# A change to a kernel

A Trainium2 kernel in Tile. Each change is traced through the code before it is run; then its result is given, and at the end why.

## The inputs

From the reference program:

~~~python
kernel_name = 'mk_gnn_ffn_d1_gnn_r16_c94e8f'
~~~

The reference program's inputs, by name, type and shape:

~~~text
x: float32 [3125, 768]
src: int32 [50000]
dst: int32 [50000]
L0_gnn_W1: float32 [768, 768]
L0_gnn_a_src1: float32 [8, 96]
L0_gnn_a_dst1: float32 [8, 96]
L0_gnn_b1: float32 [768]
L0_gnn_W2: float32 [768, 768]
L0_gnn_a_src2: float32 [1, 768]
L0_gnn_a_dst2: float32 [1, 768]
L0_gnn_b2: float32 [768]
L0_ffn_router_w: float32 [8, 768]
L0_ffn_probe_w: float32 [24, 768]
L0_ffn_router_emb: float32 [8, 24]
L0_ffn_fatigue: float32 [8]
L0_ffn_energy: float32 [8]
L0_ffn_w_fast1: float32 [8, 768, 192]
L0_ffn_w_slow1: float32 [8, 768, 192]
L0_ffn_h_fast1: float32 [8, 768, 192]
L0_ffn_m_gate1: float32 [8]
L0_ffn_b1: float32 [8, 192]
L0_ffn_w_fast2: float32 [8, 192, 768]
L0_ffn_w_slow2: float32 [8, 192, 768]
L0_ffn_h_fast2: float32 [8, 192, 768]
L0_ffn_m_gate2: float32 [8]
L0_ffn_b2: float32 [8, 768]
~~~

## The kernel

This version passes the check below. Parts that the changes do not touch are left out, as marked.

~~~python
import math
from contextlib import ExitStack
from itertools import chain
import numpy as np
import concourse.bass as bass
import concourse.tile as tile
from concourse import mybir
F32 = mybir.dt.float32
F16 = mybir.dt.float16
I32 = mybir.dt.int32
I16 = mybir.dt.int16
AF = mybir.ActivationFunctionType
OP = mybir.AluOpType
AX = mybir.AxisListType
PSUM = bass.MemoryType.PSUM
DRAM = bass.MemoryType.DRAM
N = 3125
C = 768
E = 50000
NT = 25
NP = NT * 128
OFF = 28
EC = 391
GT = 8
NG = 49
NTL = NG * GT
# ... lines 27 to 33 left out
MT = 56
PA = 16
MA = -(-(2 * (128 * PA - OFF) - 8 * 127) // 128)
W1W = 6 * 2 * 192 + 192
W2W = 4 * C
RR = 41
def window(g):
    d = 3 + 46 * math.sqrt((g + 0.5) / NG * (1 - (g + 0.5) / NG))
    lo = max(0, OFF - 2 * math.ceil(d / 2))
# ... lines 43 to 67 left out
class K:
    pass
def build(tc, a, upto=99):
    nc = tc.nc
    V, A, T, G, SY = nc.vector, nc.scalar, nc.tensor, nc.gpsimd, nc.sync
    es = ExitStack()
    with es:
        per = es.enter_context(tc.tile_pool(name="per", bufs=1))
        dram = es.enter_context(tc.tile_pool(name="dram", bufs=1, space=DRAM))
        pstack = es.enter_context(ExitStack())
        gnn = pstack.enter_context(tc.tile_pool(name="gnn", bufs=1, side="right"))
        qstack = pstack.enter_context(ExitStack())
        g1 = qstack.enter_context(tc.tile_pool(name="g1", bufs=1, side="right"))
# ... lines 81 to 88 left out
        idh = c16[:, 0:128]
# ... lines 90 to 99 left out
        NFL = 256
        flg = per.tile([128, 2, NFL], F32)
        nflag = [0, 0]
        def flag(kind=0):
            nflag[kind] += 1
            return flg[:, kind, nflag[kind] - 1:nflag[kind]]
        idx = gnn.tile([128, NTL], I32)
        drel = gnn.tile([128, NTL], F16)
        alall = g1.tile([128, NT, 16], F32)
# ... lines 109 to 113 left out
        rwh = per.tile([128, 6, 2, RR], F16)
# ... lines 115 to 118 left out
        tab3 = dtile("tab3", [NP, C], I32)
        rf = per.tile([128, 6, RR], F32)
        lnb = gnn.tile([128, 4], F32)
        def rsqrt_steps(out, var, t, scale, eps=1e-5, top=None):
# ... lines 123 to 153 left out
        def colmax(pool, pp, out, inp, w):
            ps = pp.tile([16, 128], F32, name="misc")
# ... lines 156 to 244 left out
        with ExitStack() as p1:
            one = p1.enter_context(tc.tile_pool(name="p1c", bufs=1))
            sb = p1.enter_context(tc.tile_pool(name="p1", bufs=2))
            pp = p1.enter_context(tc.tile_pool(name="p1p", bufs=1, space=PSUM))
            def bc(t, n):
                return bass.AP(tensor=t.tensor, offset=t.offset, ap=[[0, 128], [1, n]])
            xt, XN, XH, XL, XT, PH, TB = {}, {}, {}, {}, {}, {}, {}
            def load_x(i):
                xt[i] = sb.tile([128, C], F32, name="xt", bufs=7)
                SY.dma_start(xt[i], a["x"][128 * i:128 * i + 128, :])
            mv = one.tile([128, NT, 2], F32)
            rs = one.tile([128, NT], F32)
            nm = one.tile([128, NT], F32)
            tn = one.tile([128, 3, 5], F32)
            def stats(i):
                st = sb.tile([128, 2, 6], F32, name="st")
                V.bn_stats(st[:, 0], xt[i][:, 0:384])
                V.bn_stats(st[:, 1], xt[i][:, 384:768])
                V.bn_aggr(mv[:, i], st)
            def scale(i0, i1):
# ... lines 265 to 270 left out
                XN[i] = sb.tile([128, C], F32, name="xn")
# ... lines 272 to 275 left out
                XL[i] = sb.tile([128, C], F16, name="xl")
                (V if i < 2 else G).tensor_tensor(XL[i], XN[i], XH[i], op=OP.subtract)
            def transp(i):
                XT[i] = sb.tile([128, 2, 6, 128], F16, name="xT", bufs=4)
                for hl, s in ((0, XH.pop(i)), (1, XL.pop(i))):
                    pt = pp.tile([128, 6, 128], F16, name=f"pt{hl}")
# ... lines 282 to 302 left out
            def mm(i):
                PH[i] = ph = pp.tile([128, 1024], F32, name="ph", bufs=2)
                cols = ((0, 512), (512, C + 16 if i >= VL else C))
                for k in range(6):
                    xh, xl = XT[i][:, 0, k, :], XT[i][:, 1, k, :]
# ... lines 308 to 311 left out
            def mm_v():
                PH["v"] = pv = pp.tile([128, VL, 16], F32, name="misc")
                for i in range(VL):
                    for k in range(6):
                        xh, xl = XT[i][:, 0, k, :], XT[i][:, 1, k, :]
# ... lines 317 to 341 left out
            def fin2(i):
                tb = tbs[i % 3]
                hi, lo = halves(tb)
# ... lines 345 to 467 left out
            def router_pe(s, q):
                rw, pw = RWP["w"], RWP["p"][0:24]
                ps = pp.tile([128, 512], F32, name="misc")
# ... lines 471 to 493 left out
            dst = one.tile([128, NTL], I32)
# ... lines 495 to 532 left out
            with tc.manual_schedule():
# ... lines 534 to 551 left out
                for tb in tbs:
                    hi, lo = halves(tb)
# ... lines 554 to 591 left out
                for i in range(NT + 3):
# ... lines 593 to 619 left out
                    if i + 5 < NT:
# ... lines 621 to 624 left out
                        if i + 5 == NT - 1:
                            steps.append(scale(NT - 2, NT))
# ... lines 627 to 633 left out
                    if i == 0:
                        A.activation(b1s, b1s, AF.Copy, scale=64.0)
                    for f, args in sorted(jobs.get(i, []), key=lambda x: -x[1][-1] if x[1] else 0):
# ... lines 637 to 640 left out
                V.tensor_reduce(mx[:, 0:8], alall[:, :, 0:8].rearrange("p i h -> p h i"), op=OP.max, axis=AX.X)
                V.tensor_reduce(mx[:, 8:16], alall[:, :, 0:8].rearrange("p i h -> p h i"), op=OP.min, axis=AX.X)
# ... lines 643 to 645 left out
                sp = one.tile([128, 8], F32)
                V.tensor_tensor(sp, M1[:, 0:8], M1[:, 8:16], op=OP.add)
                V.tensor_scalar(sp, sp, 64.0 * 11.0, None, op0=OP.is_gt)
                V.tensor_reduce(flag(1), sp, op=OP.add, axis=AX.X)
                alm = one.tile([128, NT, 16], F32)
                V.tensor_copy(alm[:, :, 0:8], alall[:, :, 8:16])
                V.tensor_tensor(alm[:, :, 8:16], alall[:, :, 8:16], M1[:, None, 0:8].to_broadcast([128, NT, 8]), op=OP.add)
                V.scalar_tensor_tensor(alm[:, :, 8:16], alm[:, :, 8:16], 0.2, alm[:, :, 8:16], op0=OP.mult, op1=OP.max)
                A.activation(almh[:, 0:NT, 0], alm, AF.Copy)
                V.scalar_tensor_tensor(almh[:, 0:NT, 1], alm, 1.0, almh[:, 0:NT, 0], op0=OP.mult, op1=OP.subtract,
                                       accum_out=flag())
        if "d_idx" in a:
            SY.dma_start(a["d_al"], alall)
            SY.dma_start(a["d_drel"], drel)
            SY.dma_start(a["d_flg"], flg.rearrange("p a b -> p (a b)"))
        if upto == 1:
            return
        gstack = es.enter_context(ExitStack())
        gp = gstack.enter_context(tc.tile_pool(name="gp", bufs=1))
        mid = gstack.enter_context(tc.tile_pool(name="mid", bufs=1))
        big = gp.tile([128, 8 * (W1W + W2W)], F16, name="big")
        GB = []
        for j in range(3):
            o = (j + 2) % 3 * GT * GW
            g = big[:, o:o + GT * GW].rearrange("p (t c) -> p t c", t=GT)
            G.memset(g[:, :, RW1:], 0.0)
            GB.append(g)
        w1s = big[:, 0:8 * W1W].rearrange("p (e c) -> p e c", e=8)
        w2s = big[:, 8 * W1W:].rearrange("p (e k c) -> p e k c", e=8, k=4)
        rt = mid.tile([128, NT, RR], F32)
# ... lines 676 to 678 left out
        mv2 = mid.tile([128, NT, 2], F32)
        al2 = mid.tile([128, NT, 2], F32)
        xgr = [mid.tile([128, 2 * C], F16, name=f"xg{j}") for j in range(2)]
        iota8t = mid.tile([128, 128, 8], F16)
        A.activation(iota8t, iota128[:, :, None].to_broadcast([128, 128, 8]), AF.Copy)
        on16 = mid.tile([128, 128], F16)
        G.memset(on16, 0.0)
        G.memset(on16[0:1], 16.0)
        G.memset(on16[32:33], 16.0)
# ... lines 688 to 693 left out
        done = set()
# ... lines 695 to 697 left out
        def item(f, name, need=None, xt=False):
            def g():
                f()
            g.name, g.need, g.xt = name, need, xt
            return g
        def pop(q):
            for j, f in enumerate(q):
                need, name = getattr(f, "need", None), getattr(f, "name", None)
                if getattr(f, "xt", False) and lock[0]:
                    continue
                if need is None or need in done or need[1] < 0:
                    q.pop(j)()
                    done.add(name)
                    return True
            return False
        def front(lp, pp, tab, rw, H, moving, sbufs, share=False):
# ... lines 714 to 716 left out
            def gather(b, t):
                G.indirect_dma_start(out=GB[b % 3][:, t, 0:rw].bitcast(I32), out_offset=None, in_=tab,
                                     in_offset=bass.IndirectOffsetOnAxis(ap=idx[:, GT * b + t:GT * b + t + 1], axis=0))
# ... lines 720 to 725 left out
            def tr(b):
                ps = pp.tile([128, 512], F32, name="pt")
                pt = ps.bitcast(F16)[:, 0:512].rearrange("p (j c) -> p j c", j=4)
                if share:
                    EE[b] = ps[:, 256:]
                o = OH.pop(b)
                for j in range(GT // 2):
                    T.transpose(pt[:, j, :], o[:, 2 * j:2 * j + 2, :].rearrange("p t d -> p (t d)"), idh)
                OT[b] = lp.tile([128, GT // 2, 128], F16, name="oT")
                A.activation(OT[b], pt, AF.Copy)
# ... lines 736 to 773 left out
        with ExitStack() as l1:
            lp = l1.enter_context(tc.tile_pool(name="l1", bufs=2))
            one = l1.enter_context(tc.tile_pool(name="l1c", bufs=1))
            pp = l1.enter_context(tc.tile_pool(name="l1p", bufs=1, space=PSUM))
            Y, QY, RP = {}, {}, {}
# ... lines 779 to 791 left out
            def alx(m):
                ps = pp.tile([128, 512], F32, name="e")
# ... lines 794 to 805 left out
            def smm(b, t):
                c0, c1 = window(b)
                if t == 0:
                    Y[b] = pp.tile([128, 2, 512], F32, name="Y", bufs=2)
# ... lines 810 to 825 left out
            def flip(i):
                RP[i] = pp.tile([128, 2, 512], F32, name="R")
                for h in range(H1):
                    T.transpose(RP[i][:, h // 4, 97 * (h % 4):97 * (h % 4) + 97], QY[i][:, h].rearrange("p u c -> p (u c)"),
                                idf[0:97, 0:97])
                QY.pop(i)
            bg = []
# ... lines 833 to 860 left out
            def some(n):
                while n > 0 and bg:
                    bg.pop(0)()
                    n -= 1
            with tc.manual_schedule():
# ... lines 866 to 868 left out
                for it in range(-2, NG + 1):
                    on = lambda d: 0 <= it + d < NG
                    def part(t0, t1):
                        for t in range(t0, min(t1, tiles(it))):
                            smm(it, t)
                            if on(3) and t < tiles(it + 3):
                                f.gather(it + 3, t)
# ... lines 876 to 882 left out
                    if on(1):
                        f.wb(it + 1)
                    if on(2):
                        f.oh(it + 2)
                    if on(1):
                        f.wc(it + 1)
                        f.build(it + 1, 0, 4)
                    some(1)
                    if on(0):
                        part(0, 4)
                    if on(2) and it % 2 == 0:
                        alx((it + 2) // 2)
                    if on(2):
                        f.tr(it + 2)
                    if on(-1) and it % 2 == 0 or it == NG:
                        i = (it - 1) // 2
                        flip(i)
                        pair(i)
                    if on(1):
                        f.build(it + 1, 4, 8)
                    if on(0):
                        part(4, GT)
                    some(2)
                    if on(2):
                        f.ex(it + 2)
                some(100)
            k = one.tile([128, NT, H1], F32)
            V.tensor_scalar(k, zall, 4.0, None, op0=OP.is_lt)
            V.tensor_scalar(k[:, 0], k[:, 0], vfirst, None, op0=OP.mult)
            V.tensor_scalar(k[:, NT - 1], k[:, NT - 1], vlast, None, op0=OP.mult)
            V.tensor_reduce(flag(1), k, op=OP.add, axis=AX.XY)
        if "d_al2" in a:
            SY.dma_start(a["d_al2"], al2)
            SY.dma_start(a["d_flg2"], flg.rearrange("p a b -> p (a b)"))
        if upto == 2:
            return
        def drive(gen, bg):
            def run():
                try:
                    bg[next(gen)].append(run)
                except StopIteration:
                    pass
            return run
        LS = []
        for ph in range(2):
            m = (MA, MT - MA)[ph]
            q = K()
            q.idm = mid.tile([128, m], I32, name=f"idm{ph}")
            q.idg = mid.tile([128, m], I32, name=f"idg{ph}")
            q.gs = mid.tile([128, m], F32, name=f"gs{ph}")
            q.ei = mid.tile([128, m], I32, name=f"ei{ph}")
            LS.append(q)
        def lists(one, bank, ph):
            n, m, L = (PA, NT)[ph], (MA, MT - MA)[ph], LS[ph]
# ... lines 937 to 1053 left out
            for n0 in range(0, nn, SG):
# ... lines 1055 to 1068 left out
                acc = bank()[:, 0:3 * m]
# ... lines 1070 to 1079 left out
            R = NP if ph else 128 * PA
# ... lines 1081 to 1085 left out
            V.tensor_tensor(id2[:, 0], id2[:, 0], id2[:, 1], op=OP.subtract)
            yield 3
            V.scalar_tensor_tensor(L.idm, ac[:, 0], 2048.0, id2[:, 0], op0=OP.add, op1=OP.add)
            yield 3
            V.tensor_scalar(L.idg, L.idm, R - 1, None, op0=OP.min)
            yield 3
            V.tensor_tensor(L.gs, ac[:, 1], ac[:, 2], op=OP.add)
# ... lines 1093 to 1098 stand in the diff
            pp = l2a.enter_context(tc.tile_pool(name="l2q", bufs=1, space=PSUM))
            tmp = l2a.enter_context(tc.tile_pool(name="l2t", bufs=1))
            G.memset(AL2, 0.0)
            mx = tmp.tile([128, 2], F32)
            M2 = tmp.tile([128, 2], F32)
            V.tensor_reduce(mx[:, 0:1], al2[:, :, 0], op=OP.max, axis=AX.X)
            V.tensor_reduce(mx[:, 1:2], al2[:, :, 0], op=OP.min, axis=AX.X)
# ... lines 1106 to 1108 left out
            V.tensor_scalar(flag(1), mx[:, 0:1], 64.0 * 11.0, None, op0=OP.is_gt)
            alm = tmp.tile([128, NT, 2], F32)
            ah = tmp.tile([128, NT + 1, 2, 2], F16)
            G.memset(ah[:, NT], 0.0)
            V.tensor_copy(alm[:, :, 0], al2[:, :, 1])
            V.tensor_scalar(alm[:, :, 1], al2[:, :, 1], M2[:, 0:1], None, op0=OP.add)
            V.scalar_tensor_tensor(alm[:, :, 1], alm[:, :, 1], 0.2, alm[:, :, 1], op0=OP.mult, op1=OP.max)
            V.tensor_copy(ah[:, 0:NT, 0], alm)
            V.scalar_tensor_tensor(ah[:, 0:NT, 1], alm, 1.0, ah[:, 0:NT, 0], op0=OP.mult, op1=OP.subtract,
                                   accum_out=flag())
            ps = pp.tile([128, 8, 128], F32)
            for j in range(8):
                for s in range(2):
                    T.matmul(ps[:, j, 0:4 * NT], shift[:, j, s], ah[:, s:s + NT].rearrange("p m l c -> p (m l c)"),
                             start=(s == 0), stop=(s == 1))
            for r in range(2):
                o = slice(64 * r, 64 * r + 64)
# ... lines 1126 to 1131 stand in the diff
            one = l2.enter_context(tc.tile_pool(name="l2d", bufs=1))
            w2 = one.tile([128, 6, 2, C], F16)
# ... lines 1134 to 1150 stand in the diff
            f = front(sp, pa, tab2, RW2, 1, moving2, 2, True)
            def chunk(y, k):
                return y[:, k // 4, YW * (k % 4):YW * (k % 4) + YW]
            def smm2(b, t):
                c0, c1 = window(b)
                if t == 0:
                    Y[b] = pp.tile([128, 2, 512], F32, name="Y")
                    for j in range(2):
                        T.matmul(Y[b][:, j, 0:(4, 3)[j] * YW], zero, c16[:, 0:(4, 3)[j] * YW], start=True, stop=False,
# ... lines 1160 to 1162 left out
                for k in range(6):
                    y = chunk(Y[b], k)[:, o]
# ... lines 1165 to 1167 left out
                                 skip_group_check=True)
                for l in range(2):
                    T.matmul(chunk(Y[b], 6)[:, o], ones, s[:, t, l, 0, 0:c1 - c0], start=False,
                             stop=(t == tiles(b) - 1 and l == 1), skip_group_check=True)
            bg = [[], [], [], [], [], []]
            old = {2: [], 4: []}
            NE = 8
# ... lines 1175 to 1186 stand in the diff
                    for k in range(k0, k0 + 3):
                        for j, (y, l) in enumerate(((YH[i], 0), (YH[i], 1), (YL[i], 0))):
                            for n0, n1 in ((0, 512), (512, C)):
                                T.matmul(q.ps[:, n0:n1], y[:, k, :], w2[:, k, l, n0:n1], start=(k == 0 and j == 0),
# ... lines 1191 to 1249 stand in the diff
                i, par = divmod(u, 2)
                s = slice(64 * par, 64 * par + 64)
                if par == 0:
                    YH[i] = lp.tile([128, 6, 128], F16, name="yh")
                    YL[i] = lp.tile([128, 6, 128], F16, name="yl")
                q = K()
                q.n = CY[(u + 1) % 2]
                if u < NG:
                    q.y = Y.pop(u)
                    q.n = lp.tile([128, 7, 64], F32, name="n")
                def ya(j):
                    if u < NG:
                        k0, k1 = ((0, 4), (4, 7))[j]
                        yv = q.y[:, j, 0:(k1 - k0) * YW].rearrange("p (k c) -> p k c", c=YW)
                        V.tensor_tensor(q.n[:, k0:k1], yv[:, :, 0:64], CY[(u + 1) % 2][:, k0:k1], op=OP.add)
                        A.activation(CY[u % 2][:, k0:k1, 0:YW - 64], yv[:, :, 64:], AF.Copy)
                def yb():
                    n = q.n
                    rz = lp.tile([128, 2, 64], F32, name="rz")
                    lo, hi = OFF if u == 0 else 0, N + OFF - 64 * NG if u == NG else 64
                    V.tensor_scalar(rz[:, 0], n[:, 6], 1e-30, None, op0=OP.max)
                    V.tensor_reduce(zm[:, u:u + 1], n[:, 6, lo:hi], op=OP.min, axis=AX.X)
                    V.reciprocal(rz[:, 1], rz[:, 0])
                    yn = lp.tile([128, 6, 64], F32, name="yn", bufs=1)
                    V.tensor_tensor(yn, n[:, 0:6], rz[:, 1, None, :].to_broadcast([128, 6, 64]), op=OP.mult)
                    A.activation(YH[i][:, :, s], yn, AF.Copy)
                    def low():
                        V.scalar_tensor_tensor(YL[i][:, :, s], yn, 1.0, YH[i][:, :, s], op0=OP.mult, op1=OP.subtract,
                                               accum_out=flag())
                        if par:
                            pair(i)
                    bg[1].insert(0, low)
                q.ya, q.yb = ya, yb
                return q
            q3 = one.tile([128, PA, 24], F32)
            tn3 = one.tile([128, 3, NT], F32)
            gn = route_const(mid, tn3, q3)
            def first():
                yield from route_part(one, rt, gn, tn3, q3, roh, rgt, 0, PA)
                yield from lists(one, lambda: pa.tile([128, 512], F32, name="xt"), 0)
            def load_w(*todo):
                for w, e in todo:
                    if w == 1:
                        SY.dma_start(w1s[:, e], w1d[e])
                    else:
                        SY.dma_start(w2s[:, e, 0:3], w2d[e, 0:384].rearrange("(k p) c -> p k c", p=128))
                        SY.dma_start(w2s[0:66, e, 3], w2d[e, 384:450])
            loads = {NG - 3: [(1, e) for e in range(5)],
                     NG - 2: [(1, 5), (1, 6), (1, 7), (2, 0), (2, 6), (2, 7)],
                     NG - 1: [(2, e) for e in range(1, 6)]}
            man = gstack.enter_context(ExitStack())
            man.enter_context(tc.manual_schedule())
# ... lines 1302 to 1308 stand in the diff
                        n -= 1
                def part(t0, t1):
                    for t in range(t0, t1):
                        if on(0) and t < tiles(it):
                            smm2(it, t)
                        if it >= 0 and on(3) and t < tiles(it + 3):
                            f.gather(it + 3, t)
# ... lines 1316 to 1322 stand in the diff
                part(0, 4)
# ... lines 1324 to 1331 stand in the diff
                if on(1):
                    f.wa(it + 1)
                if e:
                    e.ya(0)
                if on(1):
                    f.wb(it + 1)
                if e:
                    e.ya(1)
                if on(1):
                    f.wc(it + 1)
# ... lines 1342 to 1359 stand in the diff
                    f.tr(it + 2)
                some(1, 1)
                dv(2)
                some(1, 1)
                dv(2)
                some(1, 1)
                dv(2)
                some(5, 1)
                some(1, 1)
                dv(2)
                slot()
                for _ in range(NE):
# ... lines 1372 to 1381 stand in the diff
        if "d_rt" in a:
            SY.dma_start(a["d_rt"][:, 0:NT], rt[:, 0:NT])
            SY.dma_start(a["d_al2"], al2)
            SY.dma_start(a["d_flg2"], flg.rearrange("p a b -> p (a b)"))
        if upto == 3:
            return
        pstack.close()
        with ExitStack() as m:
# ... lines 1390 to 1410 stand in the diff
                S1[t] = sa.tile([128, W1W], F16, name="s1")
                V.tensor_copy(S1[t], w1s[:, bass.ds(REG[t], 1), :].rearrange("p a b -> p (a b)"))
            def stage2(t):
                S2[t] = sb.tile([128, 4, C], F16, name="s2", bufs=3)
# ... lines 1415 to 1432 stand in the diff
                        T.matmul(hp, xT[:, k + xl, :], s1[:, o:o + 192], start=(k == 0 and j == 0), stop=False)
                T.matmul(hp, on16, s1[:, 12 * 192:], start=False, stop=True)
            def act(t):
                rl = sb.tile([128, 192], F32, name="rl")
                A.activation(rl, HP[t][:, 0:192], AF.Relu, scale=2.0 ** -9)
                hq = sb.tile([128, 192], F32, name="hq")
                V.tensor_tensor(hq, rl, rl, op=OP.mult)
                h3 = H3[t % 2]
                A.activation(h3[:, 0:384].rearrange("p (l c) -> p l c", l=2), hq[:, None, :].to_broadcast([128, 2, 192]), AF.Copy,
                             accum_out=flag())
                G.tensor_tensor(h3[:, 384:576], hq, h3[:, 0:192], op=OP.subtract)
            def htr(t):
                ps = HP.pop(t).bitcast(F16)[:, 384:].rearrange("p (k c) -> p k c", k=5)
                for k in range(5):
                    T.transpose(ps[:, k, :], H3[t % 2][:, 128 * k:128 * k + 128], idh)
                HT[t] = sb.tile([128, 5, 128], F16, name="ht")
                A.activation(HT[t], ps, AF.Copy)
            def mm2(t):
                L, u, R = lst(t)
                y, ht, s2 = yp[:, t % 2], HT.pop(t), S2.pop(t)
                cs = ((0, 512), (512, C)) if t % 2 == 0 else ((0, 256), (256, C))
                for j, (k, w, r) in enumerate(((0, 0, 128), (1, 1, 128), (2, 2, 128), (3, 0, 128), (4, 3, 66))):
                    for n0, n1 in cs:
                        T.matmul(y[:, n0:n1], ht[0:r, k, :], s2[0:r, w, n0:n1], start=(j == 0), stop=(j == 4))
                ys = sb.tile([128, C], F32, name="ys")
# ... lines 1458 to 1463 stand in the diff
            def paced(gen):
                for k in gen:
                    yield "V", COST[k]
            CV, CA = 0.5, 0.7
            COST = {3: 0.3, 4: 0.5}
            work = paced(second())
# ... lines 1470 to 1476 stand in the diff
                while nxt[0] and (credit[nxt[0][0]] > 0 or v > 99):
                    credit[nxt[0][0]] -= nxt[0][1]
                    nxt[0] = next(work, None)
            for t in range(-5, MT):
                on = lambda d: 0 <= t + d < MT
# ... lines 1482 to 1491 stand in the diff
                more(CV)
                if on(1):
                    htr(t + 1)
                    stage2(t + 1)
# ... lines 1496 to 1501 stand in the diff
        bad = per.tile([128, 1], I32)
        with ExitStack() as m:
            one = m.enter_context(tc.tile_pool(name="fl", bufs=1))
            pp = m.enter_context(tc.tile_pool(name="flp", bufs=1, space=PSUM))
            k = one.tile([128, NFL], F32)
            V.tensor_scalar(k, flg[:, 0], -1e30, None, op0=OP.is_gt)
            V.scalar_tensor_tensor(k, flg[:, 0], 1e30, k, op0=OP.is_lt, op1=OP.mult)
            b2 = one.tile([128, 3], F32)
            V.tensor_reduce(b2[:, 0:1], k, op=OP.add, axis=AX.X)
            V.tensor_scalar(b2[:, 0:1], b2[:, 0:1], float(NFL), None, op0=OP.is_lt)
            V.tensor_reduce(b2[:, 1:2], flg[:, 1], op=OP.max, axis=AX.X)
# ... lines 1513 to 1515 left out
            ps = pp.tile([128, 1], F32)
            T.matmul(ps, ones, bh, start=True, stop=True)
            V.tensor_copy(bad, ps)
# ... lines 1519 to 1521 left out
def slow(tc, a, dram, c16, c32, rf, route, rsqrt):
    nc = tc.nc
    V, A, T, G, SY = nc.vector, nc.scalar, nc.tensor, nc.gpsimd, nc.sync
    iota128 = c16[:, 320:448]
    idf = c32[:, 0:128]
    sh = dram.tile([NP, C + 8], F32, name="sh")
    sd = dram.tile([NP, 8], F32, name="sd")
    sv = dram.tile([NP, C], F32, name="sv")
# ... lines 1530 to 1536 left out
        SY.dma_start(x, bass.AP(tensor=t.tensor, offset=t.offset, ap=[[0, 128], [1, n]]))
        return x
    def norm(sb, x, scale):
        st = sb.tile([128, 2, 6], F32, name="st")
        V.bn_stats(st[:, 0], x[:, 0:384])
        V.bn_stats(st[:, 1], x[:, 384:768])
        mv = sb.tile([128, 2], F32, name="mv")
        V.bn_aggr(mv, st)
        tn = sb.tile([128, 3, 1], F32, name="tn")
        rs = sb.tile([128, 1], F32, name="rs")
# ... lines 1547 to 1550 left out
    def transposed(sb, pp, x):
        pt = pp.tile([128, 8, 128], F32, name="pt")
        for k in range(6):
            T.transpose(pt[:, k], x[:, 128 * k:128 * k + 128], idf)
        xT = sb.tile([128, 6, 128], F32, name="xT")
        V.tensor_copy(xT, pt[:, 0:6])
        return xT
    def project(src, W, As, Ad, H, ln):
        with ExitStack() as m:
            one = m.enter_context(tc.tile_pool(name="so", bufs=1))
            sb = m.enter_context(tc.tile_pool(name="ss", bufs=1))
            pp = m.enter_context(tc.tile_pool(name="sp", bufs=1, space=PSUM))
# ... lines 1563 to 1565 left out
            with tc.For_i(0, NT, 1) as i:
# ... lines 1567 to 1569 left out
                xT = transposed(sb, pp, n)
# ... lines 1571 to 1585 left out
    def gat(H, bias, last):
        D = C // H
        with ExitStack() as m:
            one = m.enter_context(tc.tile_pool(name="so", bufs=1))
            sb = m.enter_context(tc.tile_pool(name="ss", bufs=1))
            pp = m.enter_context(tc.tile_pool(name="sp", bufs=1, space=PSUM))
# ... lines 1592 to 1596 left out
            with tc.For_i(0, NT, 1) as b:
# ... lines 1598 to 1600 left out
                with tc.For_i(0, EC, 1) as t:
# ... lines 1602 to 1611 left out
                    G.indirect_dma_start(out=g, out_offset=None, in_=sh,
                                         in_offset=bass.IndirectOffsetOnAxis(ap=ix[:, 0], axis=0))
                    dd = sb.tile([128, 8], F32, name="dd")
                    G.indirect_dma_start(out=dd, out_offset=None, in_=sd,
                                         in_offset=bass.IndirectOffsetOnAxis(ap=ix[:, 1], axis=0))
# ... lines 1617 to 1652 left out
                    ps = pp.tile([128, 1024], F32, name="ps")
# ... lines 1654 to 1684 left out
    with ExitStack() as m:
        one = m.enter_context(tc.tile_pool(name="so", bufs=1))
        sb = m.enter_context(tc.tile_pool(name="ss", bufs=1))
        pp = m.enter_context(tc.tile_pool(name="sp", bufs=1, space=PSUM))
        rf256 = one.tile([128, 6, RR], F32)
        V.tensor_scalar(rf256, rf, 256.0, None, op0=OP.mult)
        with tc.For_i(0, NT, 1) as i:
# ... lines 1692 to 1695 left out
            xT = transposed(sb, pp, n)
# ... lines 1697 to 1702 left out
        rt = one.tile([128, NT, RR], F32)
# ... lines 1704 to 1708 left out
        V.tensor_tensor(ge, ge, q, op=OP.add)
        SY.dma_start(sg.rearrange("(i p) c -> p i c", p=128), ge)
    with ExitStack() as m:
        one = m.enter_context(tc.tile_pool(name="so", bufs=1))
        sb = m.enter_context(tc.tile_pool(name="ss", bufs=1))
        pp = m.enter_context(tc.tile_pool(name="sp", bufs=1, space=PSUM))
# ... lines 1715 to 1729 left out
        with tc.For_i(0, NT, 1) as i:
# ... lines 1731 to 1737 left out
            xT = transposed(sb, pp, n)
            for e in range(8):
                hp = pp.tile([96, 2, 256], F32, name="hp")
# ... lines 1741 to 1751 left out
                yb = sb.tile([128, C], F32, name="yb")
# ... lines 1753 to 1795 left out
~~~

## The check

Each version is built for the chip and then run in the instruction-level simulator with its race detector on. The run must end, and the outputs must be finite and agree with the reference within bounds. A version can fail by a data race, a semaphore race, a deadlock, NaN or inf, wrong values, a read of memory that it has not written, or a refusal by the build. The simulator fills memory that was never written with NaN and refuses most reads of bytes that still belong to an earlier tile. Tile gives a tile its slot at its first write; tiles of one tag take their slots in the order in which the code first writes them, while other ready work may be reordered; a deadlock over slots is found when the kernel is built.

## Change 1, to the kernel above

~~~diff
--- before.py
+++ after.py
@@ -1093,6 +1093,22 @@
             yield 3
             V.tensor_scalar(L.gs, L.gs, 2.0 ** -24, None, op0=OP.mult)
             yield 3
+        XG, mpt = {}, []
+        def lst(t):
+            return (LS[0], t, 128 * PA) if t < MA else (LS[1], t - MA, NP)
+        def gather(t):
+            L, u, R = lst(t)
+            XG[t] = xgr[t % 4]
+            G.indirect_dma_start(out=XG[t].bitcast(I32), out_offset=None, in_=tab3[0:R],
+                                 in_offset=bass.IndirectOffsetOnAxis(ap=L.idg[:, u:u + 1], axis=0))
+        def flip(dst, src):
+            pt = mpt[0].tile([128, 16, 128], F16, name="pt")
+            for k in range(12):
+                T.transpose(pt[:, k + (2 if k > 5 else 0), :], src[:, 128 * k:128 * k + 128], idh)
+            A.activation(dst[:, 0:6], pt[:, 0:6], AF.Copy)
+            A.activation(dst[:, 6:12], pt[:, 8:14], AF.Copy)
+        def tr(t):
+            flip(XT[(t + 2) % 3], XG.pop(t))
         out = a["out"]
         AL2 = mid.tile([128, 8, NT, 2, 2, 2], F16)
         with ExitStack() as l2a:
@@ -1126,6 +1142,10 @@
                 A.activation(AL2[o, :, :, :, r], ps[o, :, 0:4 * NT].rearrange("p j (m l c) -> p j m l c", l=2, c=2),
                              AF.Copy)
         qstack.close()
+        hold = gstack.enter_context(tc.tile_pool(name="hold", bufs=1))
+        XB = [hold.tile([128, C], F32, name=f"xb{j}") for j in range(3)]
+        XT = [hold.tile([128, 12, 128], F16, name=f"xT{j}") for j in range(3)]
+        tails = K()
         with ExitStack() as l2:
             sp = l2.enter_context(tc.tile_pool(name="l2s", bufs=2))
             lp = l2.enter_context(tc.tile_pool(name="l2", bufs=2))
@@ -1134,17 +1154,16 @@
             b2b = one.tile([128, C], F32)
             CY = [one.tile([128, 7, 64], F32, name=f"cz{j}") for j in range(2)]
             zm = one.tile([128, NG + 1], F32)
-            rs2 = one.tile([128, NT], F32)
-            nm2 = one.tile([128, NT], F32)
             SY.dma_start(w2, w2b.rearrange("k p (l c) -> p k l c", l=2))
             t = a["b2"]
             SY.dma_start(b2b, bass.AP(tensor=t.tensor, offset=t.offset, ap=[[0, 128], [1, C]]))
             for c in CY:
                 G.memset(c, 0.0)
             pa = l2.enter_context(tc.tile_pool(name="l2p", bufs=1, space=PSUM))
-            px = l2.enter_context(tc.tile_pool(name="l2x", bufs=1, space=PSUM))
+            pxs = ExitStack()
+            px = pxs.enter_context(tc.tile_pool(name="l2x", bufs=1, space=PSUM, side="right"))
             pp = l2.enter_context(tc.tile_pool(name="l2y", bufs=2, space=PSUM))
-            Y, YH, YL, XB = {}, {}, {}, {}
+            Y, YH, YL = {}, {}, {}
             def moving2(b, j, hl):
                 jj = 4 * b + j
                 return AL2[:, jj % 8, jj // 8, hl].rearrange("p q c -> p (q c)")
@@ -1175,12 +1194,52 @@
             Q = {}
             def load_x(i):
                 if i < NT:
-                    XB[i] = lp.tile([128, C], F32, name="xb", bufs=3)
-                    SY.dma_start(XB[i], a["x"][128 * i:128 * i + 128, :])
+                    SY.dma_start(XB[i % 3], a["x"][128 * i:128 * i + 128, :])
             for i in range(3):
                 load_x(i)
+            def post(q, i, lp, sp):
+                xb, q.T = XB[i % 3], XT[i % 3]
+                def stats():
+                    st = lp.tile([128, 2, 6], F32, name="st")
+                    V.bn_stats(st[:, 0], xb[:, 0:384])
+                    V.bn_stats(st[:, 1], xb[:, 384:768])
+                    q.mv = lp.tile([128, 2], F32, name="mv")
+                    V.bn_aggr(q.mv, st)
+                def root():
+                    q.r = lp.tile([128, 4], F32, name="r")
+                    A.activation(q.r[:, 0:1], q.mv[:, 1:2], AF.Ln, bias=lnb[:, 2:3])
+                    A.activation(q.r[:, 1:2], q.r[:, 0:1], AF.Exp, bias=lnb[:, 3:4], scale=-0.5)
+                def ln():
+                    u, y, rs, nm = [q.r[:, j:j + 1] for j in range(4)]
+                    V.scalar_tensor_tensor(u, y, -0.5 / 256.0, y, op0=OP.mult, op1=OP.mult)
+                    V.scalar_tensor_tensor(u, q.mv[:, 1:2], 1e-5, u, op0=OP.add, op1=OP.mult)
+                    V.scalar_tensor_tensor(rs, u, 1.5, y, op0=OP.add, op1=OP.mult)
+                    V.scalar_tensor_tensor(nm, q.mv[:, 0:1], -1.0, rs, op0=OP.mult, op1=OP.mult)
+                    q.n = lp.tile([128, C], F32, name="xn", bufs=1)
+                    A.activation(q.n, xb, AF.Identity, scale=rs, bias=nm)
+                    q.t = sp.tile([128, 2 * C], F16, name="xr")
+                    A.activation(q.t[:, 0:C], q.n, AF.Copy)
+                def lo():
+                    V.tensor_tensor(q.t[:, C:], q.n, q.t[:, 0:C], op=OP.subtract)
+                    SY.dma_start(tab3[128 * i:128 * i + 128, :], q.t.bitcast(I32))
+                    load_x(i + 3)
+                def tr(k0):
+                    pt = q.bank().bitcast(F16)[:, 0:768].rearrange("p (k c) -> p k c", k=6)
+                    for k in range(6):
+                        T.transpose(pt[:, k, :], q.t[:, 128 * (k0 + k):128 * (k0 + k) + 128], idh)
+                    A.activation(q.T[:, k0:k0 + 6], pt, AF.Copy)
+                def rtr():
+                    r = q.bank()
+                    for k in range(6):
+                        for j, (xl, hl) in enumerate(((0, 0), (0, 1), (6, 0))):
+                            T.matmul(r[:, 0:RR], q.T[:, k + xl, :], rwh[:, k, hl], start=(k == 0 and j == 0),
+                                     stop=(k == 5 and j == 2))
+                    A.activation(rt[:, i], r[:, 0:RR], AF.Copy)
+                q.stats, q.root, q.ln, q.lo, q.tr, q.rtr = stats, root, ln, lo, tr, rtr
             def pair(i):
                 q = Q[i] = K()
+                xb = XB[i % 3]
+                G.tensor_tensor(xb, xb, b2b, op=OP.add)
                 def w2mm(k0):
                     if k0 == 0:
                         q.ps = px.tile([128, 1024], F32, name="X") if i < NT - 2 else pp.tile([128, 1024], F32, name="Y")
@@ -1191,59 +1250,32 @@
                                          stop=(k == 5 and j == 2))
                     if k0 == 0:
                         done.add(("half", i))
-                    else:
-                        bg[5].append(item(x1, ("x1", i), ("lo", i - 3)))
+                    elif i < NT - 3:
+                        bg[5].append(item(x1, ("x1", i)))
                 def x1():
-                    q.x = lp.tile([128, C], F32, name="x1", bufs=3)
+                    V.scalar_tensor_tensor(xb, q.ps[:, 0:C], 2.0 ** -14, xb, op0=OP.mult, op1=OP.add)
+                    SY.dma_start(out[128 * i:128 * i + 128, :], xb)
                     if i < NT - 3:
-                        V.tensor_tensor(XB[i], XB[i], b2b, op=OP.add)
-                    V.scalar_tensor_tensor(q.x, q.ps[:, 0:C], 2.0 ** -14, XB.pop(i), op0=OP.mult, op1=OP.add)
-                    SY.dma_start(out[128 * i:128 * i + 128, :], q.x)
-                    load_x(i + 3)
-                    bg[1].append(stats)
-                def stats():
-                    st = lp.tile([128, 2, 6], F32, name="st")
-                    V.bn_stats(st[:, 0], q.x[:, 0:384])
-                    V.bn_stats(st[:, 1], q.x[:, 384:768])
-                    V.bn_aggr(mv2[:, i], st)
-                    bg[1] += [root, q.ln, q.lo]
-                def root():
-                    q.r = lp.tile([128, 4], F32, name="r")
-                    A.activation(q.r[:, 0:1], mv2[:, i, 1:2], AF.Ln, bias=lnb[:, 2:3])
-                    A.activation(q.r[:, 1:2], q.r[:, 0:1], AF.Exp, bias=lnb[:, 3:4], scale=-0.5)
-                def ln():
-                    y, u = q.r[:, 1:2], q.r[:, 2:3]
-                    V.scalar_tensor_tensor(u, y, -0.5 / 256.0, y, op0=OP.mult, op1=OP.mult)
-                    V.scalar_tensor_tensor(u, mv2[:, i, 1:2], 1e-5, u, op0=OP.add, op1=OP.mult)
-                    V.scalar_tensor_tensor(rs2[:, i:i + 1], u, 1.5, y, op0=OP.add, op1=OP.mult)
-                    V.scalar_tensor_tensor(nm2[:, i:i + 1], mv2[:, i, 0:1], -1.0, rs2[:, i:i + 1], op0=OP.mult, op1=OP.mult)
-                    q.n = q.x
-                    A.activation(q.n, q.x, AF.Identity, scale=rs2[:, i:i + 1], bias=nm2[:, i:i + 1])
-                    q.t = sp.tile([128, 2 * C], F16, name="xr")
-                    A.activation(q.t[:, 0:C], q.n, AF.Copy)
+                        bg[1].extend(q.chain)
+                q.i, q.x1, q.w2mm = i, x1, w2mm
+                q.bank = lambda: pa.tile([128, 512], F32, name="xt")
+                post(q, i, lp, sp)
                 def lo():
-                    V.tensor_tensor(q.t[:, C:], q.n, q.t[:, 0:C], op=OP.subtract)
-                    SY.dma_start(tab3[128 * i:128 * i + 128, :], q.t.bitcast(I32))
-                    q.T = sp.tile([128, 12, 128], F16, name="xT")
-                    bg[2].append(item(lambda: tr(0), None, None, True))
-                    bg[2].append(item(lambda: tr(6), ("tr", i), None, True))
-                q.ln, q.lo = item(ln, ("ln", i), ("tr", i - 3)), item(lo, ("lo", i), ("rtr", i - 2))
-                def tr(k0):
-                    pt = pa.tile([128, 6, 128], F16, name="xt")
-                    for k in range(6):
-                        T.transpose(pt[:, k, :], q.t[:, 128 * (k0 + k):128 * (k0 + k) + 128], idh)
-                    A.activation(q.T[:, k0:k0 + 6], pt, AF.Copy)
-                    if k0:
-                        bg[4].append(item(rtr, ("rtr", i), None, True))
+                    q.lo()
+                    bg[2].append(item(lambda: q.tr(0), None, None, True))
+                    bg[2].append(item(tr6, ("tr", i), None, True))
+                def tr6():
+                    q.tr(6)
+                    bg[4].append(item(rtr, ("rtr", i), None, True))
                 def rtr():
-                    r = pa.tile([128, 512], F32, name="xt")
-                    for k in range(6):
-                        for j, (xl, hl) in enumerate(((0, 0), (0, 1), (6, 0))):
-                            T.matmul(r[:, 0:RR], q.T[:, k + xl, :], rwh[:, k, hl], start=(k == 0 and j == 0),
-                                     stop=(k == 5 and j == 2))
-                    A.activation(rt[:, i], r[:, 0:RR], AF.Copy)
+                    q.rtr()
                     if i == PA - 1:
                         bg[3].append(drive(first(), bg))
+                q.chain = [q.stats, q.root, item(q.ln, ("ln", i), ("tr", i - 2)), item(lo, ("lo", i), ("rtr", i - 3))]
+                if i >= NT - 3:
+                    if i == NT - 3:
+                        bg[0].append(item(lambda: w2mm(0), None, ("x1", i - 1)))
+                    return
                 bg[0].append(item(lambda: w2mm(0), None, ("x1", i - 1 if i < NT - 2 else -1)))
                 bg[0].append(item(lambda: w2mm(3), ("w2", i), ("half", i)))
             def epi2(u):
@@ -1302,7 +1334,7 @@
             for b in range(3):
                 for t in range(tiles(b)):
                     f.gather(b, t)
-            for it in range(-2, NG + 1):
+            for it in range(-2, NG - 1):
                 on = lambda d: 0 <= it + d < NG
                 def some(k, n):
                     while n > 0 and pop(bg[k]):
@@ -1316,7 +1348,7 @@
                 def dv(n=1):
                     some(3, n)
                 def slot():
-                    pop(old[4]) or pop(old[2]) or it >= NG - 1 and (pop(bg[4]) or pop(bg[2]))
+                    pop(old[4]) or pop(old[2])
                 for k in (2, 4):
                     old[k] += bg[k]
                     bg[k].clear()
@@ -1324,8 +1356,6 @@
                 slot()
                 part(4, GT)
                 load_w(*loads.get(it, []))
-                if it >= NG - 1:
-                    slot()
                 if on(2):
                     f.oh(it + 2)
                 e = epi2(it - 1) if it > 0 else None
@@ -1342,18 +1372,6 @@
                     f.build(it + 1)
                 if e:
                     e.yb()
-                if it >= NG - 1:
-                    some(1, 1)
-                if it == NG - 1:
-                    for i in range(NT - 3, NT):
-                        V.tensor_tensor(XB[i], XB[i], b2b, op=OP.add)
-                    some(0, 3)
-                    continue
-                if it == NG:
-                    epi2(NG).yb()
-                    some(1, 1)
-                    some(0, 2)
-                    break
                 dv(2)
                 some(0, 1)
                 if on(2):
@@ -1372,10 +1390,57 @@
                     dv()
                 if on(2):
                     f.ex(it + 2)
+            while bg[3]:
+                some(3, 1)
+            for t in range(2):
+                gather(t)
+            it = NG - 1
             for k in (2, 4):
-                bg[k][0:0] = old[k]
-            while any(bg):
-                assert any([pop(bg[k]) for k in (0, 0, 1, 5, 2, 1, 2, 1, 4, 3, 3, 3, 3)])
+                old[k] += bg[k]
+                bg[k].clear()
+            def rest(n=1):
+                for _ in range(n):
+                    pop(old[4]) or pop(old[2]) or pop(bg[4]) or pop(bg[2])
+            p, q = Q[NT - 3], Q.get(NT - 2)
+            some(0, 9)
+            p.w2mm(3)
+            part(0, 4)
+            rest()
+            part(4, GT)
+            load_w(*loads[it])
+            rest()
+            e = epi2(it - 1)
+            e.ya(0)
+            e.ya(1)
+            e.yb()
+            some(1, 99)
+            p.x1()
+            p.chain[0]()
+            pxs.close()
+            mpt.append(gstack.enter_context(tc.tile_pool(name="mop", bufs=1, space=PSUM, side="right", reuse_waits="tile")))
+            q = Q[NT - 2]
+            q.w2mm(0)
+            rest()
+            q.w2mm(3)
+            tr(0)
+            rest()
+            e = epi2(it)
+            e.ya(0)
+            e.ya(1)
+            p.chain[1]()
+            e.yb()
+            epi2(it + 1).yb()
+            some(1, 2)
+            r = Q[NT - 1]
+            p.chain[2]()
+            p.chain[3]()
+            rest(9)
+            tr(1)
+            q.x1()
+            r.w2mm(0)
+            r.w2mm(3)
+            r.x1()
+            assert not any(bg) and not any(old.values())
             k = one.tile([128, 1], F32)
             V.tensor_reduce(k, zm, op=OP.min, axis=AX.X)
             V.tensor_scalar(flag(1), k, 4.0, None, op0=OP.is_lt)
@@ -1390,21 +1455,13 @@
             sa = m.enter_context(tc.tile_pool(name="moa", bufs=2, reuse_waits="tile"))
             sb = m.enter_context(tc.tile_pool(name="mo", bufs=2, reuse_waits="tile"))
             one = m.enter_context(tc.tile_pool(name="moc", bufs=1, reuse_waits="tile"))
-            pa = m.enter_context(tc.tile_pool(name="mop", bufs=1, space=PSUM, reuse_waits="tile"))
             ph = m.enter_context(tc.tile_pool(name="moh", bufs=2, space=PSUM, reuse_waits="tile"))
             pp = m.enter_context(tc.tile_pool(name="moy", bufs=1, space=PSUM, reuse_waits="tile"))
             xgr += [sa.tile([128, 2 * C], F16, name=f"xg{j}", bufs=1) for j in (2, 3)]
             yp = pp.tile([128, 2, C], F32, name="yp")
             q3 = one.tile([128, NT - PA, 24], F32)
             tn3 = one.tile([128, 3, NT], F32)
-            XG, S1, S2, XT2, HP, HT, REG = {}, {}, {}, {}, {}, {}, {}
-            def lst(t):
-                return (LS[0], t, 128 * PA) if t < MA else (LS[1], t - MA, NP)
-            def gather(t):
-                L, u, R = lst(t)
-                XG[t] = xgr[t % 4]
-                G.indirect_dma_start(out=XG[t].bitcast(I32), out_offset=None, in_=tab3[0:R],
-                                     in_offset=bass.IndirectOffsetOnAxis(ap=L.idg[:, u:u + 1], axis=0))
+            S1, S2, HP, HT, REG = {}, {}, {}, {}, {}
             def stage1(t):
                 L, u, R = lst(t)
                 REG[t] = V.value_load(L.ei[0:1, u:u + 1], min_val=0, max_val=7)
@@ -1415,18 +1472,9 @@
                 r = bass.ds(REG.pop(t), 1)
                 V.tensor_copy(S2[t][:, 0:3], w2s[:, r, 0:3].rearrange("p a k c -> p (a k) c"))
                 V.tensor_copy(S2[t][0:66, 3], w2s[0:66, r, 3].rearrange("p a c -> p (a c)"))
-            def flip(dst, src):
-                pt = pa.tile([128, 16, 128], F16, name="pt")
-                for k in range(12):
-                    T.transpose(pt[:, k + (2 if k > 5 else 0), :], src[:, 128 * k:128 * k + 128], idh)
-                A.activation(dst[:, 0:6], pt[:, 0:6], AF.Copy)
-                A.activation(dst[:, 6:12], pt[:, 8:14], AF.Copy)
-            def tr(t):
-                XT2[t] = sa.tile([128, 12, 128], F16, name="xT")
-                flip(XT2[t], XG.pop(t))
             def mm1(t):
                 HP[t] = ph.tile([128, 512], F32, name="hp")
-                hp, s1, xT = HP[t][:, 0:192], S1.pop(t), XT2.pop(t)
+                hp, s1, xT = HP[t][:, 0:192], S1.pop(t), XT[(t + 2) % 3]
                 for k in range(6):
                     for j, (xl, hl) in enumerate(((0, 0), (0, 1), (6, 0))):
                         o = (2 * k + hl) * 192
@@ -1458,6 +1506,13 @@
                 A.activation(ys, y, AF.Copy, scale=L.gs[:, u:u + 1])
                 G.indirect_dma_start(out=out[0:R], out_offset=bass.IndirectOffsetOnAxis(ap=L.idm[:, u:u + 1], axis=0),
                                      in_=ys, in_offset=None, compute_op=OP.add, bounds_check=R - 1, oob_is_err=False)
+            q, r = Q[NT - 2], Q[NT - 1]
+            for x in (q, r):
+                post(x, x.i, sb, sb)
+                x.T = sb.tile([128, 12, 128], F16, name="xTt", bufs=1)
+                x.bank = lambda: pp.tile([128, 512], F32, name="rt")
+            early = {-3: [q.stats, q.root, q.ln], -2: [q.lo, lambda: q.tr(0)], -1: [r.stats, lambda: q.tr(6), r.root, r.ln],
+                     0: [q.rtr, r.lo], 1: [lambda: r.tr(0)], 2: [lambda: r.tr(6)], 3: [r.rtr]}
             def second():
                 yield from route_part(one, rt, gn, tn3, q3, roh, rgt, PA, NT)
                 yield from lists(one, lambda: pp.tile([128, 512], F32, name="rt"), 1)
@@ -1470,7 +1525,7 @@
             credit = {"V": 0.0, "A": 0.0}
             nxt = [next(work)]
             def more(v, s=0.0):
-                if t < 0:
+                if t <= max(early):
                     return
                 credit["V"] = min(credit["V"] + v, 2.0)
                 credit["A"] = min(credit["A"] + s, 2.0)
@@ -1482,10 +1537,12 @@
                 if on(5):
                     if t + 5 == MA:
                         more(1000, 1000)
-                    gather(t + 5)
+                    if t + 5 > 1:
+                        gather(t + 5)
                 if on(3):
                     stage1(t + 3)
-                    tr(t + 3)
+                    if t + 3 > 1:
+                        tr(t + 3)
                 if on(2):
                     mm1(t + 2)
                     act(t + 2)
@@ -1496,6 +1553,8 @@
                 more(CV)
                 if on(0):
                     mm2(t)
+                for g in early.get(t, []):
+                    g()
                 more(CV, CA)
             man.close()
         gstack.close()
~~~

### Trace

1. Hunks in order.
   - `lst`, `gather`, `flip` and `tr` move ahead of layer 2. `mpt` is filled later.
   - A new pool `hold` on `gstack` holds three `XB` (3072 B each) and three `XT` (3072 B each).
   - `rs2` and `nm2` go. The `px` pool gets its own stack `pxs`, on the right side.
   - `load_x` writes `XB[i % 3]`. `post` makes `stats`, `root`, `ln`, `lo`, `tr`, `rtr`. The needs become ln(i) on tr(i-2) and lo(i) on rtr(i-3).
   - `pair` adds `b2b` on GpSimd and writes x1 in place.
   - The loop ends at `NG - 2`, followed by a straight tail. `mop` opens on `gstack` after `pxs.close()`.
   - In the expert phase, tiles NT-2 and NT-1 run `post` from the `early` table, and `more` returns while `t <= 3`.

2. Can `pair(i)` add `b2b` to a buffer not yet reloaded? pair(i) runs from `low` with u = 2i+1, so at it = 2i+2. The two `w2mm` halves follow at 2i+3 and 2i+4. `some(5, 1)` then runs x1(i), and `some(1, 1)` runs stats(i). At it = 2i+5 the four bg[1] pops are low, root, ln, lo, and `lo` calls `load_x(i + 3)`. pair(i+3) comes at 2i+8. For i = 0, lo is at 5 and pair(3) at 8. The reload is issued first, and its write is ordered behind the output DMA's read by Tile's dependency tracking.

3. Can lo(i) be popped ahead of ln(i), given that `pop` skips an item whose need is unmet? That needs tr(i-2) open while rtr(i-3) is done. lo(i-2) is at 2i+1, and its transposes reach `old[2]` at 2i+2, before ln at 2i+5. Only the `lock` on `xt` could stretch this, and its lines are left out.

4. Buffers. tr(i) overwrites `XT[i % 3]` only after lo(i), which needs rtr(i-3), the last reader. `xr` has two slots, and ln(i) follows tr(i-2), the last reader of that slot. `xn` has one slot, and lo(i-1) precedes ln(i). These hold.

5. PSUM. In layer 2, X is 4096 B, two banks. `pt` of `mop` is 16*128*2 = 4096 B, two banks, so it fits what `pxs.close()` gives up. In the expert phase: `mop` 2, `moh` 2, `yp` 2*768*4 = 6144 B or 3, `rt` 1, in all 8 banks. That fits exactly.

6. Do the bank views suit `q.tr`? `q.bank().bitcast(F16)[:, 0:768]` takes 768 of 1024 halves in one bank, with unit step and even runs. The transpose output is legal.

7. Tail. `while bg[3]: some(3, 1)` finishes `first()` only if its `run` is not parked in bg[4]. `COST` has key 4, so some yields do park it. A `run` parked there would be caught by `assert not any(bg)` after later rests move it back to bg[3]. How many steps are left at that point depends on omitted lines. `gather(0)` reads `LS[0].idg` and rows 0 to 2047 of `tab3`, written by lo(0) to lo(15). Those rows are issued far earlier.

8. x1 for the last tiles. p = NT-3 runs x1, then chain[0] to chain[3]; its lo puts tr and rtr in bg[2] and bg[4], and `rest(9)` runs them. So rt[:, 22] is written. Of `x1` and the chain, q and r run only `x1` here. Their results stay in `XB[23 % 3]` = XB[2] and `XB[24 % 3]` = XB[0]. `hold` lives on `gstack`, so both survive. load_x(25) is guarded by `if i < NT`.

9. What do q and r still need in the expert phase? Take `early`: t = -3 runs `q.stats, q.root, q.ln`, and t = -1 runs `r.root`. Among the operands, by pool, are:
   - `xb`: hold, alive.
   - `rwh`: per, alive.
   - `rt`: mid, alive.
   - `tab3`: DRAM, alive.
   - `q.r`, `q.mv`: sb, alive.
   - `lnb`, in `A.activation(q.r[:, 0:1], q.mv[:, 1:2], AF.Ln, bias=lnb[:, 2:3])` and in the Exp with `lnb[:, 3:4]`.

   The declaration is `lnb = gnn.tile([128, 4], F32)`, and `gnn` was entered on `pstack`. Between layer 2 and the expert phase stands `pstack.close()`, which the diff leaves in place. Thus both roots read a tile whose pool has been closed.

10. Is there another name or copy that rescues it? No hunk touches `lnb`, no copy goes into `hold` or `mid`, and `post` closes over the same object. In the old code every `root` was drained by `while any(bg)` before `pstack.close()`, so this late read is new. From the close on, a later pool may be placed on its bytes. `moa`, `mo` and `moc` are allocated after it, and they now carry about 12 KiB more (`xr` 6144, `xn` 3072, `xTt` 3072, less `xT` 6144) beside 18 KiB of `hold`. `big` alone is 8*(2496+3072)*2 = 89088 B. Whether a left-side pool reaches the right-side bytes of `gnn` cannot be totalled from printed lines.

11. A second place: `nxt = [next(work)]` still runs at once. It executes `route_part(..., PA, NT)` up to its first yield before the loop at t = -5. rt[:, 23] is written by `q.rtr` at t = 0 and rt[:, 24] by `r.rtr` at t = 3. The guard in `more` holds back only the later steps. If the first segment reads rt[:, 16:25], two columns were never written. The body of `route_part` is left out, so this stays possible, not shown.

12. The later part of `second()` is safe. `more` starts at t = 4, after `r.rtr`. MA = 24, so `more(1000, 1000)` comes at t = 19, before gather(24). List-0 gathers touch rows below 2048 only, so late tab3 rows 23 and 24 do no harm there. The adds into `out` for those tiles come after `r.x1`.

13. Weighing. The strongest finding is the read of `lnb` at t = -3, after `pstack.close()`. The early `next(work)` may read rt columns 23 and 24 before their writers, which is the same class. The builder might instead refuse the use of a released tile or find a cycle over slots, and if nothing reuses those bytes the values could survive. The forecast is a read of memory that no longer belongs to the tile.

Verdict before the run: it reads memory that it has not written, or goes out of bounds (chance of passing: 22 in 100).

### Result

The version deadlocked.

~~~text
DeadlockException: Deadlock detected!
Tile yn_30252 (needed by I-30253, InstTensorTensor from kernel.py::1306) is waiting for a slot of tag 'yn' (without tag= or offset=, a tile's tag is its name) of pool 'l2' (bufs=1); all of that tag's slots are held by yn_30245.
If the tiles on a line above must be live at the same time, raise bufs= for their tag or give some of them another tag.
  line 1851, in kernel: with tile.TileContext(nc) as tc:
~~~

## Trying a fix

The message says that tile `yn_30252` of pool `l2`, needed by I-30253, waits for the tag's only slot, held by `yn_30245`. In the tail, `e.yb()` of `epi2(it)` writes `yn` and queues `low`, its last reader. `epi2(it + 1).yb()` writes the next `yn` before `some(1, 2)` runs that `low`. Under `manual_schedule` the write stands ahead of the read that frees its slot. The removed code ran `some(1, 1)` between the two. A repair must restore that order; a second slot would spend 1536 B more. The earlier `e.yb()` is already followed by `some(1, 99)`. Two other points are changed with it: `lnb`, which step 9 finds read after `pstack.close()`, moves to `per`, and step 11's `next(work)`, which likely reads `rt` columns too early, is put off.

~~~diff
--- before.py
+++ after.py
@@ -119,5 +119,5 @@
         tab3 = dtile("tab3", [NP, C], I32)
         rf = per.tile([128, 6, RR], F32)
-        lnb = gnn.tile([128, 4], F32)
+        lnb = per.tile([128, 4], F32)
         def rsqrt_steps(out, var, t, scale, eps=1e-5, top=None):
             w = out.shape[1]
@@ -1430,6 +1430,7 @@
             p.chain[1]()
             e.yb()
+            some(1, 1)
             epi2(it + 1).yb()
-            some(1, 2)
+            some(1, 1)
             r = Q[NT - 1]
             p.chain[2]()
@@ -1524,5 +1525,5 @@
             work = paced(second())
             credit = {"V": 0.0, "A": 0.0}
-            nxt = [next(work)]
+            nxt = [("V", 0.0)]
             def more(v, s=0.0):
                 if t <= max(early):
~~~

The first `low` now reads its `yn` before the second is written, and the second `low` still runs `pair(NT - 1)` before `Q[NT - 1]` is taken. `lnb` in `per` outlives the experts for 16 B per partition, before padding. The zero-cost entry in `nxt` starts `second()` only once `more` passes its guard, after `r.rtr`. The main risk is a further slot cycle in the expert phase, which the first deadlock could have hidden. Chance of passing: 71 in 100.

The patched version gave wrong values.

~~~text
output 0 (3125, 768): relative error 4.276e-02 (under 2e-2 is asked for); farthest at (2596, 222): -0.9311282634735107 for 0.24321402609348297
~~~

### A second try, on top of the first

The first patch cured the deadlock; a fault that it hid now shows. Row 2596 lies in tile 20, also if `OFF` is added. Tile 20's transposes go to `XT[2]`, and `rtr` routes from it. In the tail, `tr(0)` overwrites that buffer after three single `rest()` pops. Without a backlog `rtr(20)` falls at `it` 47. Likely, steps of `first()` held `lock` or took slots, leaving tr6(20), tr0(21) and tr6(21). Those use up the three pops, so `rtr(20)` reads gathered tokens. In the loop lo(i) waits for `rtr(i - 3)`; the direct call to `tr(0)` has no such need. The queues must therefore be empty before the tail. Draining there also keeps a late `lo` ahead of the `pair` that reuses its `XB`, and unfinished lists ahead of `gather(0)`.

~~~diff
--- before.py
+++ after.py
@@ -1391,6 +1391,6 @@
                 if on(2):
                     f.ex(it + 2)
-            while bg[3]:
-                some(3, 1)
+            while any(bg[1:5]) or any(old.values()):
+                assert any(pop(x) for x in (bg[3], old[4], old[2], bg[4], bg[2], bg[1]))
             for t in range(2):
                 gather(t)
~~~

All queued work of tiles up to 21, `rtr(20)` included, is now traced before `tr(0)` writes `XT[2]`, and `first()` ends before `gather(0)`. Tile 22 uses `XT[1]` and is still drained by `rest(9)`. The generator in `any` stops at the first pop, so `bg[1]` is served only when the rest cannot move. The risk is that the backlog is an inference from omitted lines: if tile 20 is spoiled elsewhere, the wrong values remain. Chance of passing: 66 in 100.

The patched version passed the check.

The patched version passed; it was not run on a chip. The pass confirms that work queued before the tail caused the wrong values. It does not show which backlog, nor that `rtr(20)` was the late step, since the same drain also moves late `lo` items and list steps: the try guessed at left-out lines. "The queues must therefore be empty" is too strong: the loop leaves `bg[0]` and `bg[5]`, and of the queued readers of `XT[2]` only `rtr(20)` has to precede `tr(0)`. The patch cures the fault but over-orders: it also traces tile 21's queued steps ahead of the whole tail. A drain just before `tr(0)`, with the `bg[3]` loop kept, was another place. The first try's "A repair must restore that order" is too strong as well: a second slot for `yn`, which the message offers, would also break that cycle. The `lnb` and `nxt` hunks remain unproven.

## Why change 1 failed

The deciding rule is Tile's slot rule in the stated check: under manual order a write cannot take a slot that only a later instruction on the same engine frees. The removed `if it >= NG - 1: some(1, 1)` kept this order before the change.

The second fault falls under another rule. The three `XT` tiles are fixed, so no slot guards their contents. Tile orders accesses to one tile as the code traces them, and a reader traced after the next write gets the new data without any message. Before the change layer 2 and the experts had `xT` tiles of their own, and `while any(bg)` emptied the queues before the experts' first `tr`. That `rtr(20)` was the late reader is only likely, since it rests on left-out lines.

On a chip. The build stops while the instructions are being ordered, so no program exists and nothing reaches a chip.

The trace in hindsight. No step walked `yb` and `low` through the tail. Step 7 starts the tail and step 8 goes straight to x1 and the chains; both passed over `epi2(it + 1).yb()` behind `e.yb()`. The printed `bufs=1`, the deferred `low` and the removed `some(1, 1)` showed the cycle.

Steps 9 and 13 forecast failure from `lnb` after `pstack.close()`. The build stopped on the slot cycle before any read could be simulated, so that finding did not decide this result. The first try moved `lnb` together with other hunks, so no run tested it alone.

Step 3's "Only the `lock`" is too narrow. If a step of `first()` is parked in `bg[4]`, as step 7 allows, it also takes a `slot()` pop ahead of the transposes.

Step 10 miscounts: 6144 + 3072 + 3072 less 6144 is 6144 B, about 6 KiB, not 12.

Step 11's early `next(work)` was likewise mended together with the rest and never tested alone.

Step 4's "These hold" covers `XT` reuse inside the loop only. The tail's `tr(0)` writes `XT[2]`, which tile 20 also uses, with no wait for `rtr(20)`. The run after the first try gave wrong values, farthest in tile 20, and the patched version, which drains the queues first, passed.

To carry over. When a scheduled loop's last trips are rewritten as straight code under manual order, list each pool tile whose last reader sits in a queued closure, and check that this closure is popped before the first write of the tile that needs its slot; with `bufs=1` that is the next tile of the tag. Do the same for fixed tiles reused by index: there a late reader raises no deadlock and reads the wrong data.
